# A change to a kernel

A Trainium2 kernel in raw Bass. Each change is traced through the code before it is run; then its result is given, and at the end why.

## The inputs

From the reference program:

~~~python
kernel_name = 'mk_perceiver_d4_seqx_r4_c803b6'
~~~

The reference program's inputs, by name, type and shape:

~~~text
x: float32 [2, 256, 256]
ctx_1024: float32 [2, 4096, 256]
L0_xattn_Wk: float32 [256, 256]
L0_xattn_Wv: float32 [256, 256]
L0_xattn_bv: float32 [256]
L0_xattn_Wq: float32 [256, 256]
L0_xattn_bq: float32 [256]
L0_xattn_Wo: float32 [256, 256]
L0_xattn_bo: float32 [256]
L0_attn_Wq: float32 [256, 256]
L0_attn_bq: float32 [256]
L0_attn_Wk: float32 [256, 256]
L0_attn_bk: float32 [256]
L0_attn_Wv: float32 [256, 256]
L0_attn_bv: float32 [256]
L0_attn_dist_emb: float32 [1023, 16]
L0_ffn_w_router: float32 [256, 8]
L0_ffn_w_up: float32 [7, 256, 1024]
L0_ffn_w_gate: float32 [7, 256, 1024]
L0_ffn_w_down: float32 [7, 1024, 256]
L0_ffn_ws_up: float32 [256, 1024]
L0_ffn_ws_gate: float32 [256, 1024]
L0_ffn_ws_down: float32 [1024, 256]
L1_xattn_ln_m_g: float32 [256]
L1_xattn_ln_m_b: float32 [256]
L1_xattn_ln_l_g: float32 [256]
L1_xattn_ln_l_b: float32 [256]
L1_xattn_Wq: float32 [256, 1024]
L1_xattn_Wkv: float32 [256, 2048]
L1_xattn_Wout: float32 [1024, 256]
L1_attn_Wq: float32 [256, 256]
L1_attn_Wk: float32 [256, 256]
L1_attn_Wv: float32 [256, 256]
L1_attn_Wo: float32 [256, 256]
L1_attn_Wbet: float32 [256, 16]
L1_attn_Wf: float32 [256, 16]
L1_attn_norm_w: float32 [256]
L1_ffn_Wg: float32 [256, 8]
L1_ffn_bg: float32 [8]
L1_ffn_W1: float32 [8, 256, 1024]
L1_ffn_b1: float32 [8, 1024]
L1_ffn_W2: float32 [8, 1024, 256]
L1_ffn_b2: float32 [8, 256]
L2_xattn_Wq: float32 [256, 256]
L2_xattn_bq: float32 [256]
L2_xattn_Wk: float32 [256, 256]
L2_xattn_bk: float32 [256]
L2_xattn_Wv: float32 [256, 256]
L2_xattn_bv: float32 [256]
L2_xattn_Wo: float32 [256, 256]
L2_xattn_bo: float32 [256]
L2_attn_ln1_g: float32 [256]
L2_attn_ln1_b: float32 [256]
L2_attn_Wqkv: float32 [256, 768]
L2_attn_bqkv: float32 [768]
L2_attn_Wo: float32 [256, 256]
L2_attn_bo: float32 [256]
L2_attn_ln2_g: float32 [256]
L2_attn_ln2_b: float32 [256]
L2_attn_W1: float32 [256, 1024]
L2_attn_b1: float32 [1024]
L2_attn_W2: float32 [1024, 256]
L2_attn_b2: float32 [256]
L2_ffn_expert_embeddings: float32 [8, 256]
L2_ffn_first_linear: float32 [8, 512, 256]
L2_ffn_second_linear: float32 [8, 256, 512]
L3_xattn_Wq: float32 [256, 256]
L3_xattn_bq: float32 [256]
L3_xattn_Wk: float32 [256, 256]
L3_xattn_bk: float32 [256]
L3_xattn_Wv: float32 [256, 256]
L3_xattn_bv: float32 [256]
L3_xattn_Wo: float32 [256, 256]
L3_xattn_bo: float32 [256]
L3_attn_W_in: float32 [1024, 256]
L3_attn_conv_w: float32 [512, 4]
L3_attn_conv_b: float32 [512]
L3_attn_W_x: float32 [96, 512]
L3_attn_W_dt: float32 [512, 64]
L3_attn_b_dt: float32 [512]
L3_attn_A_log: float32 [512, 16]
L3_attn_D_param: float32 [512]
L3_attn_W_out: float32 [256, 512]
L3_ffn_gate_w: float32 [16, 256]
L3_ffn_ws_in: float32 [256, 256]
L3_ffn_vs_in: float32 [256, 256]
L3_ffn_ws_out: float32 [256, 256]
L3_ffn_e_win: float32 [16, 256, 128]
L3_ffn_e_vin: float32 [16, 256, 128]
L3_ffn_e_wout: float32 [16, 128, 256]
~~~

## The kernel

This version passes the check below. Parts that the changes do not touch are left out, as marked.

~~~python
import itertools
from contextlib import ExitStack, contextmanager
import numpy as np
import concourse.bass as bass
from concourse import mybir
ALU = mybir.AluOpType
ACT = mybir.ActivationFunctionType
F32 = mybir.dt.float32
BF16 = mybir.dt.bfloat16
U32 = mybir.dt.uint32
AX = mybir.AxisListType.X
P = 128
# ... lines 13 to 16 left out
T = B * S
TT = T // P
# ... lines 19 to 35 stand in the diff
class Tensors:
    def __init__(self, nc):
        self.nc, self.held = nc, ExitStack()
    def __enter__(self):
        return self
    def __exit__(self, *said):
        return self.held.__exit__(*said)
# ... lines 43 to 49 stand in the diff
    with Tensors(nc) as t, stage(nc, name + "_load", name + "_stats", name + "_var", name + "_std", name + "_rstd", name + "_normed",
                                 name + "_turned") as (block, load, stats_done, var_done, std_done, rstd_done, normed, turned):
# ... lines 52 to 56 left out
        if dstT is not None:
            flip = t.ps(name + "_flip", [P, 2, KC, 512])
        if gain is not None:
            gb = t.sb(name + "_gb", [P, 2, KC])
            @block.sync
            def _(sp):
                sp.dma_start(gb[:, 0, :], gain).then_inc(load, 16)
                sp.dma_start(gb[:, 1, :], shift).then_inc(load, 16)
                if fetch is not None:
                    fetch(sp)
        elif fetch is not None:
            @block.sync
            def _(sp):
                fetch(sp)
# ... lines 71 to 86 left out
        def _(pe):
            if dstT is not None:
                for i in range(TT):
                    pe.wait_ge(normed, i + 1)
                    for c in range(KC):
                        m = nc.tensor.transpose(flip[:, i // HT, c, i % HT * P:(i % HT + 1) * P], dst[:, i, c * P:(c + 1) * P], k.ident[:, :])
                    m.then_inc(turned, 1)
# ... lines 94 to 109 left out
    held = Ahead(t, name, 1 + (bias is not None))
    held.w = t.sb(name + "_w", [P, chunks, D])
    held.b = t.sb(name + "_b", [P, D]) if bias is not None else None
# ... lines 113 to 116 left out
    held.issue = issue
    return held
def transpose_tokens(nc, k, src, dst, name, chunks=KC):
    with Tensors(nc) as t, stage(nc, name + "_turned", name + "_copied") as (block, turned, copied):
        flip = t.ps(name + "_flip", [P, 2, T])
        @block.tensor
        def _(pe):
            turn_chunks(nc, k, pe, src, flip, chunks, turned, copied)
        @block.scalar
        def _(act):
            copy_chunks(nc, act, flip, dst, chunks, turned, copied)
def turn_chunk(nc, k, pe, src, flip, c, turned, copied):
    if c >= 2:
        pe.wait_ge(copied, c - 1)
# ... lines 131 to 133 left out
def turn_chunks(nc, k, pe, src, flip, chunks, turned, copied):
    for c in range(chunks):
        turn_chunk(nc, k, pe, src, flip, c, turned, copied)
def copy_chunks(nc, act, flip, dst, chunks, turned, copied):
    for c in range(chunks):
# ... lines 139 to 145 stand in the diff
        srcT = t.sb(name + "_T", [P, chunks, T])
        flip = t.ps(name + "_flip", [P, 2, T])
        out = t.ps(name + "_o", [P, TT, 512])
        here, loads = (load, 16 + 16 * (bias is not None)) if held is None else (held.here, held.need)
        if held is None:
            @block.sync
            def _(sp):
                sp.dma_start(wt[:, :, :], w).then_inc(load, 16)
                if bias is not None:
                    sp.dma_start(br[:, :], bias).then_inc(load, 16)
        @block.tensor
        def _(pe):
            for c in range(chunks + 1):
                if c < chunks:
                    turn_chunk(nc, k, pe, src, flip, c, turned, copied)
                if c == 1:
                    pe.wait_ge(here, loads)
                if c >= 1:
                    pe.wait_ge(copied, c)
# ... lines 165 to 170 left out
        def _(act):
            copy_chunks(nc, act, flip, srcT, chunks, turned, copied)
        @block.vector
        def _(dve):
            if bias is not None:
                dve.wait_ge(here, loads)
                nc.vector.tensor_tensor(k.X[:, :, :], k.X[:, :, :], br[:, :].unsqueeze(1).broadcast_to([P, TT, D]), ALU.add).then_inc(summed, 1)
                dve.wait_ge(summed, 1)
            for i in range(TT):
# ... lines 180 to 186 stand in the diff
        here, loads = (load, 16 + 16 * (bias is not None)) if held is None else (held.here, held.need)
        if held is None:
            @block.sync
            def _(sp):
                sp.dma_start(wt[:, :, :], w).then_inc(load, 16)
                if bias is not None:
                    sp.dma_start(br[:, :], bias).then_inc(load, 16)
        @block.tensor
        def _(pe):
            pe.wait_ge(here, loads)
            for i in range(TT):
                for c in range(chunks):
                    m = nc.tensor.matmul(out[:, i, 0:D], srcT[:, c, i * P:(i + 1) * P], wt[:, c, :],
                                         start=(c == 0), stop=(c == chunks - 1))
                m.then_inc(mm, 1)
        @block.vector
        def _(dve):
            if bias is not None:
                dve.wait_ge(here, loads)
                for i in range(TT):
                    last = nc.vector.tensor_tensor(k.X[:, i, :], k.X[:, i, :], br[:, :], ALU.add)
                last.then_inc(summed, 1)
# ... lines 209 to 212 left out
def context_attention_one_head(nc, k, d):
# ... lines 214 to 220 left out
    with Tensors(nc) as t:
        w_load, more_load = t.sem("l0_w_load"), t.sem("l0_more_load")
        loads = [t.sem(f"l0_load{x}") for x in range(4)]
        rows_loads = [t.sem(f"l0_rows{x}") for x in range(4)]
# ... lines 225 to 235 left out
        with Tensors(nc) as u:
# ... lines 237 to 260 left out
            with Tensors(nc) as v, stage(nc, "l0q_mm", "l0q_ev", "l0q_spread", "l0q_vo_mm") as (block, mm, ev, spread, vo_mm):
# ... lines 262 to 264 left out
                def _(sp):
                    fetch_more(sp)
# ... lines 267 to 285 left out
                def _(pool):
                    nc.gpsimd.memset(V1[:, :, D:D + 1], 1.0)
                    for j in range(1, NB, 2):
                        pool.wait_ge(loads[j // (NB // 4)], 16)
                        nc.gpsimd.tensor_copy(cTb[:, :, j * 512:(j + 1) * 512], cT[:, 0, :, j * 512:(j + 1) * 512])
                @block.scalar
                def _(act):
                    act.wait_ge(w_load, 48)
                    for m in range(KC):
                        act.wait_ge(mm, m + 1)
                        nc.scalar.activation(qT[:, m, :], ps[:, m, :], ACT.Identity, bias=bq[:, m:m + 1]).then_inc(ev, 1)
                    for m in range(KC):
                        act.wait_ge(mm, KC + m + 1)
                        nc.scalar.copy(QK[:, m, :], ps[:, KC + m, :]).then_inc(ev, 1)
# ... lines 300 to 302 left out
                def _(dve):
                    for j in range(0, NB, 2):
                        dve.wait_ge(loads[j // (NB // 4)], 16)
                        nc.vector.tensor_copy(cTb[:, :, j * 512:(j + 1) * 512], cT[:, 0, :, j * 512:(j + 1) * 512])
                    for m in range(KC):
                        dve.wait_ge(ev, KC + m + 1)
                        nc.vector.tensor_copy(qkb[:, m, :], QK[:, m, :])
                    dve.wait_ge(more_load, 96)
                    for c in range(KC):
                        nc.vector.tensor_copy(bvs[:, c, :], bv[:, c:c + 1].broadcast_to([P, P])).then_inc(spread, 1)
# ... lines 313 to 319 stand in the diff
            pk = u.sb("l0_pk", [P, B, QT, NB])
# ... lines 321 to 334 left out
            def _(sp):
                def keep(b, q):
                    n = NB * b + q
                    sp.wait_ge(copied, KC * (n + 1))
                    sp.dma_start(k.normedT[b][:, :, q * 512:(q + 1) * 512], flat[:, n % 2, :, :]).then_inc(stored[n % 2], 16)
                for x in range(4):
                    sp.dma_start(V1[:, tiles[x], 0:D], d["ctx_rows"][0][:, tiles[x], :]).then_inc(rows_loads[x], 16)
# ... lines 342 to 357 left out
            def _(pool):
                pool.wait_ge(peaks, NP)
                for j in range(NB):
                    pool.wait_ge(loads[j // (NB // 4)], 32)
                    nc.gpsimd.tensor_copy(cTb[:, :, j * 512:(j + 1) * 512], cT[:, 1, :, j * 512:(j + 1) * 512]).then_inc(casts, 1)
# ... lines 363 to 522 left out
            def _(act):
                for c in range(KC):
                    act.wait_ge(turned, c + 1)
                    nc.scalar.copy(OT[:, c, :], flip[:, c, :]).then_inc(copied, 1)
            @block.vector
            def _(dve):
                nc.vector.tensor_tensor(k.X[:, :, :], k.X[:, :, :], bvo[:, :].unsqueeze(1).broadcast_to([P, TT, D]), ALU.add).then_inc(summed, 1)
                dve.wait_ge(summed, 1)
                for i in range(TT):
                    dve.wait_ge(mm, i + 1)
                    nc.vector.tensor_tensor(k.X[:, i, :], out[:, i, 0:D], k.X[:, i, :], ALU.add)
def linear_T(nc, k, srcT, dstT, w, name, bias=None, out_chunks=KC, in_chunks=KC):
    with Tensors(nc) as t, stage(nc, name + "_load", name + "_mm", name + "_ev") as (block, load, mm, ev):
        wt = t.sb(name + "_w", [P, in_chunks, out_chunks * P])
        bt = t.sb(name + "_b", [P, out_chunks])
        ps = t.ps(name + "_ps", [P, 2, T])
        loads = 16 + 16 * (bias is not None)
        @block.sync
        def _(sp):
            sp.dma_start(wt[:, :, :], w).then_inc(load, 16)
            if bias is not None:
                sp.dma_start(bt[:, :], bias).then_inc(load, 16)
# ... lines 545 to 555 left out
        def _(act):
            act.wait_ge(load, loads)
            for m in range(out_chunks):
                act.wait_ge(mm, m + 1)
                if bias is not None:
                    nc.scalar.activation(dstT[:, m, :], ps[:, m % 2, :], ACT.Identity, bias=bt[:, m:m + 1]).then_inc(ev, 1)
                else:
                    nc.scalar.copy(dstT[:, m, :], ps[:, m % 2, :]).then_inc(ev, 1)
# ... lines 564 to 571 left out
class NarrowContext:
    LAYERS = ("L2x", "L3x")
    CHUNK, CRING, SRING = 512, 4, 3
    NCH, PER = CTX // CHUNK, CHUNK // P
    PIECES = list(itertools.product(range(B), range(2), range(CTX // 512)))
    SEMS = "c_here0 c_here1 c_here2 c_here3 mm read1 read2 read3 v_mm v_ev part1 part2 out0 out1 out2 v_out0 v_out1 v_out2".split()
    def __init__(self, nc, k, d, t):
# ... lines 579 to 581 left out
        self.w_here = t.sem("n_w_here0"), t.sem("n_w_here1")
        k.keys, k.values = {}, {}
        for pre in self.LAYERS:
# ... lines 585 to 593 left out
        for l, pre in enumerate(self.LAYERS):
            sp.dma_start(self.bias[:, l, :], self.d[pre + "_b2"][0][:, 1, :]).then_inc(self.w_here[l], 16)
            sp.dma_start(self.w[:, l, :, :, :], self.d[pre + "_w3"][0][:, 1:3]).then_inc(self.w_here[l], 16)
def context_share(nc, k, d, cx, first, last, sems):
    (c_here0, c_here1, c_here2, c_here3, mm, read1, read2, read3, v_mm, v_ev, part1, part2, out0, out1, out2, v_out0, v_out1, v_out2) = sems
    c_here, outs, v_outs = (c_here0, c_here1, c_here2, c_here3), (out0, out1, out2), (v_out0, v_out1, v_out2)
    CRING, SRING, CHUNK, PER = cx.CRING, cx.SRING, cx.CHUNK, cx.PER
# ... lines 601 to 604 left out
        return sum(b for b, _, _ in mine[:q])
# ... lines 606 to 706 left out
def narrow_attention(nc, k, d, pre, KPd, Vd, OT):
# ... lines 708 to 716 left out
    NCH, PER = CTX // CHUNK, CHUNK // P
# ... lines 718 to 723 left out
    with Tensors(nc) as u, stage(nc, *[pre + "_" + n for n in names]) as (block, *sems):
# ... lines 725 to 729 left out
        bias = u.sb(pre + "_b", [P, KC])
# ... lines 731 to 814 left out
        def _(pool):
            nc.gpsimd.memset(vst[:, :, :, :, hd:VW], 1.0).then_inc(ones_in, 1)
            pool.wait_ge(ones_in, 1)
            nc.gpsimd.memset(KS[ONE:ONE + 1, 0, :, :], 1.0).then_inc(ones_rows, 1)
            pool.wait_ge(ones_rows, 1)
            nc.gpsimd.memset(KS[ONE:ONE + 1, 1, :, :], 1.0).then_inc(ones_rows, 1)
# ... lines 821 to 1060 left out
    for n, pre in (("L2_xattn_", "L2x"), ("L3_xattn_", "L3x")):
# ... lines 1062 to 1065 left out
def latent_attention(nc, k, d, pre, OT):
# ... lines 1067 to 1077 left out
    names = ("c_load0 c_load1 c_load2 c_load3 latents nt_here wq_load wk_load wv_load q_mm q_ev tile_mm tile_ev k_cast peaks peak_read peak rows row_in "
             "scored exps averaged sum_dve sum_pool den o_done chain").split()
    with Tensors(nc) as t:
# ... lines 1081 to 1086 left out
        with stage(nc, pre + "_fill", pre + "_fill1") as (block, _u, _v):
            @block.gpsimd
            def _(pool):
                nc.gpsimd.memset(mrow[:, :, :, :], 0.0)
        with nc.Fori(0, B) as b:
            with Tensors(nc) as u, stage(nc, *[pre + "_" + n for n in names]) as (block, *sems):
                (c_load0, c_load1, c_load2, c_load3, latents, nt_here, wq_load, wk_load, wv_load, q_mm, q_ev, tile_mm, tile_ev, k_cast, peaks, peak_read, peak, rows, row_in,
                 scored, exps, averaged, sum_dve, sum_pool, den, o_done, chain) = sems
                c_loads = (c_load0, c_load1, c_load2, c_load3)
                CL = CTX // 4
                w = u.sb(pre + "_w", [P, 3, KC, D])
# ... lines 1098 to 1326 left out
                def _(dve):
# ... lines 1328 to 1348 left out
                    def take_rows(g, m):
                        dve.wait_ge(rows, KC * g + m + 1)
                        for h in range(2):
                            row = slice(64 * h, 64 * h + 1)
# ... lines 1353 to 1403 left out
def experts(nc, k, pieces, name, n_experts, chunks, body, kind, weights, b1=None):
# ... lines 1405 to 1410 left out
    with nc.Fori(0, n_experts // body) as it, Tensors(nc) as t:
        with stage(nc, *[name + f"_load{i}" for i in range(PIECES)], name + "_w", name + "_in", name + "_act", name + "_hid",
# ... lines 1413 to 1431 left out
            def _(sp):
                if b1 is not None:
                    sp.dma_start(bt[:, :], b1[it]).then_inc(w_here, 16)
                for p in range(PIECES):
                    sp.dma_start(wt[:, p, :], pieces[it * PIECES + p]).then_inc(loads[p], 16)
            @block.gpsimd
            def _(pool):
                nc.gpsimd.tensor_copy(wi[:, :, :], weights[:, :, bass.ds(it * body, body)]).then_inc(w_here, 1)
# ... lines 1440 to 1484 left out
            def _(dve):
                dve.wait_ge(w_here, 17 if b1 is not None else 1)
# ... lines 1487 to 1504 left out
                    dve.wait_ge(added, TT * done)
# ... lines 1506 to 1512 stand in the diff
        ex = t.sb(name + "_ex", [P, TT, E])
# ... lines 1514 to 1524 left out
        here, LOADS = (loaded.here, loaded.loads) if K2 else (held.here, held.need)
        @block.tensor
        def _(pe):
            pe.wait_ge(here, LOADS)
# ... lines 1529 to 1545 left out
        def _(act):
            if kind == "sigmoid_top4":
                act.wait_ge(mm, 1)
                nc.scalar.activation(lg[:, :, :], ps[:, :, :], ACT.Sigmoid).then_inc(act_done, 1)
            else:
                act.wait_ge(shifted, 1)
                nc.scalar.activation(ex[:, :, :], ex[:, :, :], ACT.Exp).then_inc(act_done, 1)
# ... lines 1553 to 1631 left out
def layer0_ff(nc, k, d):
    E, CH, MT, RING = 8, 8, 10, 3
    PER = CH // 2
# ... lines 1635 to 1639 left out
    with Tensors(nc) as t:
# ... lines 1641 to 1645 left out
        small, cleared = t.sem(name + "_small"), t.sem(name + "_cleared")
        s_here = [t.sem(name + f"_s_here{p}") for p in range(PER)]
        with stage(nc, name + "_zero", name + "_pre1") as (block, zeroed, _v):
            @block.vector
            def _(dve):
                nc.vector.memset(zeros[:, :], 0.0).then_inc(zeroed, 1)
            @block.sync
            def _(sp):
                sp.dma_start(wr[:, :, :], d["f0r_wr"]).then_inc(small, 16)
                sp.dma_start(tri[:, :], d["tri_below"]).then_inc(small, 16)
                sp.dma_start(dump[:, :], d["f0_dump"]).then_inc(small, 16)
                for p in range(PER):
                    sp.dma_start(ws[:, p, :], d["f0_pieces"][(E - 1) * PER + p]).then_inc(s_here[p], 16)
                sp.wait_ge(zeroed, 1)
                sp.dma_start(xs[0:SLOTS].rearrange("(p j) f -> p (j f)", j=MT), zeros[:, :]).then_inc(cleared, 16)
# ... lines 1661 to 1667 stand in the diff
            t_here = (t_here0, t_here1, t_here2)
            wt = t.sb(name + "_wt", [P, RING * PER, PW])
# ... lines 1670 to 1726 left out
            def _(pool):
                pool.wait_ge(cleared, 16)
                pool.wait_ge(slots, 1)
                for i in range(TT):
                    pool.indirect_dma_start(xs, bass.IndirectOffsetOnAxis(to_slot[:, i:i + 1], 0), k.N[:, i, :], None).then_inc(moved, 16)
                pool.wait_ge(y_out, 16 * MT)
                for i in range(TT):
                    pool.indirect_dma_start(Z[:, i, :], None, ys, bass.IndirectOffsetOnAxis(of_slot[:, i:i + 1], 0)).then_inc(back, 16)
# ... lines 1735 to 1901 left out
def slot_loads(nc, t, d, name, E, kind):
    loaded = Kernel()
    loaded.wr = t.sb(name + "_wr", [P, KC, E])
    loaded.tri = t.sb(name + "_tri", [P, P])
    loaded.bg = t.sb(name + "_bg", [P, E])
    loaded.here = t.sem(name + "_here")
    loaded.loads = 32 + 16 * (kind == "capacity_slots")
# ... lines 1909 to 1913 left out
    loaded.issue = issue
    return loaded
def layer1_ff(nc, k, d):
    E, CH, CAP = 8, 8, -(-12 * T * 2 // 80)
    CW, TAIL = 160, 32
    RING, PER = 6, CH // 2
# ... lines 1920 to 1923 left out
    with Tensors(nc) as t:
        W = t.sb("f1_W", [P, TT, E])
        pos = t.sb("f1_pos", [P, TT, E])
        loaded = slot_loads(nc, t, d, "f1r", E, "capacity_slots")
# ... lines 1928 to 1931 left out
        pieces = [t.sem(name + f"_piece{e}") for e in range(E)]
        small, biased = t.sem(name + "_small"), t.sem(name + "_biased")
        def load_expert(sp, e):
            slot = slice(e % RING * PER, (e % RING + 1) * PER)
            sp.dma_start(wt[:, slot, :], d["f1_pieces"][e * PER:(e + 1) * PER].rearrange("x p w -> p x w")).then_inc(pieces[e], 16)
        with stage(nc, name + "_pre", name + "_pre1") as (block, _u, _v):
            @block.sync
            def _(sp):
                loaded.issue(sp)
                sp.dma_start(bt[:, :], d["f1_b1"]).then_inc(small, 16)
                sp.dma_start(iota[:, :], d["slot_iota"]).then_inc(small, 16)
                load_expert(sp, 0)
# ... lines 1944 to 1950 stand in the diff
            XT = t.sb(name + "_XT", [P, KC, E * CAP])
# ... lines 1952 to 1963 left out
            def _(sp):
                for e in range(1, RING):
                    load_expert(sp, e)
                sp.dma_start(Y[:, E:KT, :], d["f1_b2"]).then_inc(biased, 16)
                for e in range(RING, E):
                    sp.wait_ge(tail_mm, 1)
                    load_expert(sp, e)
# ... lines 1971 to 2124 left out
def layer2_ff(nc, k, d):
    E, CH, CAP = 8, 4, T // 8
    PER, PW, KT = CH // 2, 2 * (KC * P + D), E // 2
    name = "f2e"
    with Tensors(nc) as t:
        W = t.sb("f2_W", [P, TT, E])
        pos = t.sb("f2_pos", [P, TT, E])
        loaded = slot_loads(nc, t, d, "f2r", E, "capacity_tokens")
        wt = t.sb(name + "_wt", [P, E * PER, PW])
        iota = t.sb(name + "_iota", [P, CAP])
        pieces = [t.sem(name + f"_piece{e}") for e in range(E)]
        small = t.sem(name + "_small")
        def load_expert(sp, e):
            sp.dma_start(wt[:, e * PER:(e + 1) * PER, :],
                         d["f2_pieces"][e * PER:(e + 1) * PER].rearrange("x p w -> p x w")).then_inc(pieces[e], 16)
        with stage(nc, name + "_pre", name + "_pre1") as (block, _u, _v):
            @block.sync
            def _(sp):
                loaded.issue(sp)
                sp.dma_start(iota[:, :], d["slot_iota"][:, 0:CAP]).then_inc(small, 16)
                load_expert(sp, 0)
# ... lines 2146 to 2152 stand in the diff
            XT = t.sb(name + "_XT", [P, KC, E * CAP])
            hT = t.sb(name + "_h", [P, E, CH, CAP])
# ... lines 2155 to 2160 left out
            def _(sp):
                for e in range(1, E):
                    load_expert(sp, e)
            @block.gpsimd
            def _(pool):
                pool.wait_ge(marked, 1)
                nc.gpsimd.tensor_tensor(GW[:, :, :, :], G[:, :, :, :], W[:, :, :].unsqueeze(3).broadcast_to([P, TT, E, CAP]),
                                        ALU.mult).then_inc(weighted, 1)
            @block.tensor
            def _(pe):
                def up(e):
                    pe.wait_ge(pieces[e], 16)
# ... lines 2173 to 2252 left out
        held = Ahead(t, "f3r", 1)
        held.wr = t.sb("f3r_wr", [P, KC, 16])
# ... lines 2255 to 2260 left out
def expert_layouts(a, i, rows, cols, spread):
    def pieces(ins, w_out):
        e, _, h = ins[0].shape
# ... lines 2264 to 2288 left out
    a["f3_pieces"] = pieces([with_shared(i[n + "e_vin"], halves(i[n + "vs_in"])), with_shared(i[n + "e_win"], halves(i[n + "ws_in"]))],
# ... lines 2290 to 2293 left out
def latent_weights(t, d, pre):
    held = Kernel()
    held.w = t.sb(pre + "_w3", [P, 3, KC, D])
    held.bqk = t.sb(pre + "_bqk", [P, 2, KC])
    held.bv = t.sb(pre + "_bv", [P, D])
    held.loads = q_load, k_load, v_load = [t.sem(pre + "_" + n + "_load") for n in "qkv"]
# ... lines 2300 to 2305 left out
        sp.dma_start(held.bv[:, :], d[pre + "_bv"]).then_inc(v_load, 16)
# ... lines 2307 to 2313 stand in the diff
        psT = t.ps(pre + "_psT", [P, 2 * KC, T])
        psv = t.ps(pre + "_psv", [P, TT, 512])
        if fetch is not None:
            @block.sync
            def _(sp):
                fetch(sp)
        @block.tensor
        def _(pe):
            for n in range(2):
                pe.wait_ge(loads[n], 32)
                for m in range(KC):
# ... lines 2325 to 2327 left out
                    i.then_inc(qk_mm, 1)
            pe.wait_ge(v_load, 32)
            for i in range(TT):
                for c in range(KC):
                    m = nc.tensor.matmul(psv[:, i, 0:D], k.NT[:, c, i * P:(i + 1) * P], w[:, 2, c, :], start=(c == 0), stop=(c == KC - 1))
                m.then_inc(v_mm, 1)
        @block.scalar
        def _(act):
            for n, dst in enumerate((qT, kT)):
                act.wait_ge(loads[n], 32)
                for m in range(KC):
                    act.wait_ge(qk_mm, n * KC + m + 1)
                    nc.scalar.activation(dst[:, m, :], psT[:, n * KC + m, :], ACT.Identity, bias=bqk[:, n, m:m + 1])
        @block.vector
        def _(dve):
            nc.vector.memset(V[:, :, D:D + HD16], 0.0)
            dve.wait_ge(v_load, 32)
            for i in range(TT):
                dve.wait_ge(v_mm, i + 1)
                nc.vector.tensor_tensor(V[:, i, 0:D], psv[:, i, 0:D], bv[:, :], ALU.add)
def attention_tables(t, d, pre, relative):
    held = Ahead(t, pre + "_tables", 2)
    held.mask = t.sb(pre + "_mask", [P, HPC16])
    held.table = t.sb(pre + "_emb", [P, 2, 512]) if relative else t.sb(pre + "_causal", [P, QT, S])
    def issue(sp):
        sp.dma_start(held.mask[:, :], d["mask16"]).then_inc(held.here, 16)
        sp.dma_start(held.table[:, :, :], d["rel_emb" if relative else "causal"]).then_inc(held.here, 16)
    held.issue = issue
    return held
def self_attention(nc, k, d, pre, held, qT, kT, V, O, relative):
# ... lines 2358 to 2364 left out
    def where(n):
        b, n = divmod(n, NH)
        c, r = n // HPC, n % 2
# ... lines 2368 to 2374 stand in the diff
            qz = u.sb(pre + "_qz", [P, MR, S])
            load, mask = held.here, held.mask
# ... lines 2377 to 2619 left out
def layer0_self(nc, k, d):
    k.rel_scratch = nc.dram_tensor("offset_rows", (NH, 4, P, 3 * P), F32, kind="Internal").ap()
    with Tensors(nc) as t:
# ... lines 2623 to 2630 left out
def add_to(nc, dst, src, name):
    with stage(nc, name + "_unused", name + "_unused1") as (block, _u, _v):
        @block.vector
        def _(dve):
            nc.vector.tensor_tensor(dst[:, :, :], dst[:, :, :], src[:, :, :], ALU.add)
def rotation_ahead(t, d, name):
    held = Ahead(t, name, 2)
    held.rot = t.sb(name + "_r", [P, P])
    held.tab = t.sb(name + "_tab", [P, 2, T])
    def issue(sp):
        sp.dma_start(held.rot[:, :], d["rope_swap"]).then_inc(held.here, 16)
        sp.dma_start(held.tab[:, :, :], d["rope_tables"]).then_inc(held.here, 16)
# ... lines 2643 to 2649 stand in the diff
        @block.tensor
        def _(pe):
            pe.wait_ge(load, 32)
            for n, xT in enumerate(both):
                for c in range(KC):
                    nc.tensor.matmul(ps[:, n, c, :], rot[:, :], xT[:, c, :], start=True, stop=True).then_inc(mm, 1)
        @block.vector
        def _(dve):
            dve.wait_ge(load, 32)
            for n, xT in enumerate(both):
                for c in range(KC):
                    dve.wait_ge(mm, n * KC + c + 1)
                    nc.vector.tensor_tensor(tmp[:, n, c, :], ps[:, n, c, :], tab[:, 1, :], ALU.mult).then_inc(ca, 1)
                    nc.vector.tensor_tensor(xT[:, c, :], xT[:, c, :], tab[:, 0, :], ALU.mult).then_inc(cb, 1)
                for c in range(KC):
                    dve.wait_ge(ca, (n + 1) * KC)
                    dve.wait_ge(cb, (n + 1) * KC)
                    nc.vector.tensor_tensor(xT[:, c, :], xT[:, c, :], tmp[:, n, c, :], ALU.add)
def layer2_self(nc, k, d):
    with Tensors(nc) as t:
# ... lines 2670 to 2672 left out
            def _(dve):
                nc.vector.tensor_copy(X0[:, :, :], k.X[:, :, :])
        W = t.sb("s2_W", [P, TT, 1])
        b2 = t.sb("s2_b2", [P, D])
        b2_load = t.sem("s2_b2_load")
        with Tensors(nc) as u:
# ... lines 2679 to 2685 left out
            def fetch_more(sp):
                wo.issue(sp)
                sp.dma_start(b2[:, :], d["s2_b2"]).then_inc(b2_load, 16)
# ... lines 2689 to 2694 left out
            latent_projections(nc, k, d, "s2", weights, qT, kT, V, fetch=fetch_more)
            rotate(nc, k, turns, (qT, kT), "s2r")
# ... lines 2697 to 2703 stand in the diff
                dve.wait_ge(b2_load, 16)
                nc.vector.tensor_tensor(X0[:, :, :], X0[:, :, :], b2[:, :].unsqueeze(1).broadcast_to([P, TT, D]), ALU.add)
        experts(nc, k, d["s2_pieces"], "s2e", 1, 8, 1, "gelu_erf", W, b1=d["s2_b1"])
        add_to(nc, k.X, X0, "s2a")
def self_layouts(a, i, rows, cols, spread):
# ... lines 2709 to 2720 left out
    for x in "12":
        a["s2_g" + x], a["s2_h" + x] = cols(i[n + f"ln{x}_g"]), cols(i[n + f"ln{x}_b"])
# ... lines 2723 to 2748 left out
ROW = 3 * HD16 + C8
# ... lines 2750 to 2756 stand in the diff
        ga = t.sb("b_gates", [P, 2, NB, C8])
# ... lines 2758 to 2791 left out
        def _(pe):
            share.products(pe, cx.w_here)
        @block.gpsimd
        def _(pool):
            nc.gpsimd.memset(H[:, :, :, :], 0.0).then_inc(zeroed, 1)
            pool.wait_ge(load, 64)
            for s in range(C8):
                nc.gpsimd.tensor_tensor(qp[:, s, :, s:C8, :], Q[:, :, s:C8, :],
                                        K[:, :, s, :].unsqueeze(2).broadcast_to([P, NB, C8 - s, HD16]), ALU.mult).then_inc(prod, 1)
        @block.scalar
        def _(act):
            for n in range(share.turns):
                if n == share.turns // 2:
                    act.wait_ge(zeroed, 3)
                    nc.scalar.copy(pk[:, :, C8, 0:HD16], E[:, :, C8 - 1, 0].unsqueeze(2).broadcast_to([P, NB, HD16])).then_inc(done, 1)
                share.reads(act, n)
# ... lines 2808 to 2861 left out
        load = (load0, load1, load2, load3)
        share = context_share(nc, k, d, cx, first, last, shared)
        rows = t.sb("e_rows", [P, NB, C8 + 1, ROW])
# ... lines 2865 to 2900 left out
        def _(pe):
            share.products(pe)
# ... lines 2903 to 2956 left out
def layer1_self(nc, k, d):
    heads = nc.dram_tensor("delta_heads", (3, B, NH, S, HD16), F32, kind="Internal").ap()
    gates = nc.dram_tensor("delta_gates", (2, B, NH, S), F32, kind="Internal").ap()
    with Tensors(nc) as t:
# ... lines 2961 to 2964 left out
        load, nw_load = t.sem("d_load"), t.sem("g_load")
        cx = NarrowContext(nc, k, d, t)
        wo = projection_ahead(t, "dp", d, "d_wo")
        def fetch(sp):
# ... lines 2969 to 2975 stand in the diff
            v = u.sb("d_v", [P, TT, D])
# ... lines 2977 to 2982 left out
            def _(sp):
                cx.load_weights(sp)
                sp.dma_start(nw[:, :], d["d_norm_w"]).then_inc(nw_load, 16)
# ... lines 2986 to 3028 left out
            def _(dve):
# ... lines 3030 to 3040 left out
                dve.wait_ge(root, 1)
                nc.vector.reciprocal(nrm[:, :, :], nrm[:, :, :]).then_inc(root, 1)
                dve.wait_ge(root, 2)
# ... lines 3044 to 3049 left out
        with Tensors(nc) as u:
            cx.room(u)
            FIRST = 12
# ... lines 3053 to 3059 stand in the diff
            @block.tensor
            def _(pe):
                for i in range(QT):
                    for x in range(VL):
                        m = nc.tensor.transpose(ps[:, i, x, :], oA[:, i * P:(i + 1) * P, x], k.ident[:, :])
                    m.then_inc(turned, 1)
            @block.vector
            def _(dve):
                links = [0]
                def link(i):
                    links[0] += 1
                    i.then_inc(chain, 1)
                    dve.wait_ge(chain, links[0])
# ... lines 3073 to 3090 left out
            def _(act):
                act.wait_ge(root, 1)
                nc.scalar.activation(ms[:, :, :], ms[:, :, :], ACT.Sqrt).then_inc(root, 1)
        project_tokens(nc, k, O, None, "dp", held=wo)
def layer3_self(nc, k, d):
# ... lines 3096 to 3099 left out
    with Tensors(nc) as t:
# ... lines 3101 to 3110 left out
        in_load, dt_load = t.sem("m_in_load"), t.sem("m_dt_load")
        def fetch(sp):
            sp.dma_start(w[:, :, :], d["m_win"]).then_inc(in_load, 16)
# ... lines 3114 to 3120 stand in the diff
            @block.sync
            def _(sp):
                sp.dma_start(wx[:, :, :], d["m_wx"]).then_inc(dt_load, 16)
                sp.dma_start(wdt[:, :], d["m_wdt"]).then_inc(dt_load, 16)
                wo.issue(sp)
            @block.tensor
            def _(pe):
                pe.wait_ge(in_load, 48)
                for m in range(2 * DC):
                    if m >= 2:
                        pe.wait_ge(ev, m - 1)
                    for c in range(KC):
                        i = nc.tensor.matmul(ps[:, m % 2, :], w[:, c, m * P:(m + 1) * P], k.NT[:, c, :], start=(c == 0), stop=(c == KC - 1))
                    i.then_inc(mm, 1)
            @block.scalar
            def _(act):
                for m in range(2 * DC):
                    act.wait_ge(mm, m + 1)
                    if m < DC:
                        nc.scalar.copy(xp[:, m, :, KW - 1:KW - 1 + S], ps[:, m % 2, :].rearrange("p (b s) -> p b s", b=B)).then_inc(ev, 1)
                    else:
                        nc.scalar.activation(zs[:, m - DC, :], ps[:, m % 2, :], ACT.Silu).then_inc(ev, 1)
                        act.wait_ge(conv, KW * (m - DC + 1))
                        nc.scalar.activation(xc[:, m - DC, :], cv[:, (m - DC) % 2, :], ACT.Silu, bias=par[:, m - DC, 0:1]).then_inc(xc_done, 1)
                act.wait_ge(in_load, 48)
                nc.scalar.activation(A[:, :, :], A[:, :, :], ACT.Exp)
            @block.vector
            def _(dve):
                nc.vector.memset(xp[:, :, :, 0:KW - 1], 0.0).then_inc(zero, 1)
                dve.wait_ge(zero, 1)
                dve.wait_ge(in_load, 48)
                for m in range(DC):
                    dve.wait_ge(ev, m + 1)
                    if m >= 2:
                        dve.wait_ge(xc_done, m - 1)
                    o = cv[:, m % 2, :].rearrange("p (b s) -> p b s", b=B)
                    for j in range(KW):
                        tap = par[:, m, 3 + j:4 + j]
                        if j == 0:
                            i = nc.vector.tensor_scalar(o, xp[:, m, :, 0:S], tap, None, ALU.mult)
                        else:
# ... lines 3162 to 3168 stand in the diff
            inv = u.sb("n_inv", [P, DC, T])
            px = u.ps("n_px", [XD, T])
            pd = u.ps("n_pd", [P, DC, T])
            @block.tensor
            def _(pe):
                pe.wait_ge(dt_load, 32)
# ... lines 3175 to 3177 left out
                pe.wait_ge(ev, 1)
                for c in range(DC):
                    nc.tensor.matmul(pd[:, c, :], wdt[:, c * P:(c + 1) * P], dbl[0:R, :], start=True, stop=True).then_inc(dmm, 1)
            @block.scalar
            def _(act):
                act.wait_ge(mm, 1)
                nc.scalar.copy(dbl[:, :], px[:, :]).then_inc(ev, 1)
                act.wait_ge(pre, 2)
                nc.scalar.activation(e[:, :, :], e[:, :, :], ACT.Exp, scale=-1.0).then_inc(expd, 1)
                act.wait_ge(pre, 3)
                nc.scalar.activation(ln[:, :, :], w1[:, :, :], ACT.Ln).then_inc(expd, 1)
                act.wait_ge(expd, 2)
# ... lines 3190 to 3215 left out
        with Tensors(nc) as u, stage(nc, "o_dx", "o_rows", "o_crow", "o_abar", "o_seg", "o_bu", "o_scan", "o_prod", "o_sum", "o_chain") as (
# ... lines 3217 to 3268 left out
            def _(dve):
# ... lines 3270 to 3288 left out
                nc.vector.tensor_tensor(y[:, :, :], py[:, :, :], y[:, :, :], ALU.add).then_inc(chain, 1)
                dve.wait_ge(chain, DC + 1)
# ... lines 3291 to 3308 left out
class Kernel:
# ... lines 3310 to 3315 stand in the diff
        k.N = t.sb("N", [P, TT, D])
# ... lines 3317 to 3323 left out
        with stage(nc, "x_load", "unused") as (block, load, _unused):
            @block.sync
            def _(sp):
                sp.dma_start(k.X[:, :, :], d["x"]).then_inc(load, 16)
                sp.dma_start(k.ident[:, :], d["ident"]).then_inc(load, 16)
                sp.dma_start(k.iota[:, :], d["iota16"]).then_inc(load, 16)
                sp.dma_start(k.twos[:, :], d["twos"]).then_inc(load, 16)
                sp.wait_ge(load, 64)
            @block.gpsimd
            def _(pool):
                nc.gpsimd.memset(k.onesb[:, :], 1.0)
                nc.gpsimd.memset(k.ones[:, :], 1.0)
            @block.vector
            def _(dve):
                dve.wait_ge(load, 64)
                nc.vector.tensor_scalar(k.less[:, :], k.ident[:, :], -1.0, None, ALU.mult)
# ... lines 3340 to 3342 left out
        with stage(nc, "stored", "unused2") as (block, stored, _unused):
            @block.sync
# ... lines 3345 to 3350 stand in the diff
    def cols(v):
# ... lines 3352 to 3379 left out
~~~

## The check

Each version is built for the chip and then run in the instruction-level simulator with its race detector on. The run must end, and the outputs must be finite and agree with the reference within bounds. A version can fail by a data race, a semaphore race, a deadlock, NaN or inf, wrong values, a read of memory that it has not written, or a refusal by the build. The simulator fills memory that was never written with NaN and refuses most reads of bytes that still belong to an earlier tile. The race detector takes semaphore waits and drains, with what follows from them, as order. Queue order serves between TensorE's matmuls and transposes, except in the row-tile case below; on another engine it does not order a compute instruction's write after an earlier compute instruction's read, whatever the distance. It also counts as data races, when nothing orders them, two engines on one PSUM bank and 32-partition quadrant, reads included; two matmuls from different row tiles of one tiling mode into one bank and quadrant; and two Pool instructions in which different Q7 cores both read or both write the same 16 partitions, the cores being counted from each operand's start partition. A wait on an engine's compute instruction covers its earlier compute instructions. Most reads of SBUF or PSUM bytes last written under another tensor's name are refused, padding included.

## Change 1, to the kernel above

~~~diff
--- before.py
+++ after.py
@@ -19,17 +19,28 @@
 QT = S // P
 CTX = 4096
 NH = 16
+ROOM = 38
+NUMBERS = {}
+class Numbers:
+    def __init__(self, nc):
+        self.all = sorted(nc.free_semaphores)
+        assert self.all == list(range(self.all[0], self.all[0] + len(self.all)))
+        self.rows = self.all[0:ROOM], self.all[ROOM:2 * ROOM]
+        self.lasting = iter(self.all[2 * ROOM:])
+        self.stages = 0
 @contextmanager
-def stage(nc, *names, also=()):
+def stage(nc, *names):
+    numbers = NUMBERS["now"]
+    row = numbers.rows[numbers.stages % 2]
+    numbers.stages += 1
     with ExitStack() as held:
-        sems = [held.enter_context(nc.semaphore(n)) for n in names]
+        sems = [held.enter_context(nc.semaphore(n, num=row[i])) for i, n in enumerate(names)]
         with nc.Block(no_gpsimd_drain=True) as block:
             yield (block, *sems)
-        numbers = sorted(s.num for s in (*sems, *also))
-        starts = [n for n in numbers if n - 1 not in numbers]
-        runs = [range(n, next(m for m in range(n, n + len(numbers) + 1) if m not in numbers)) for n in starts]
-        for run in runs:
-            nc.all_engine_barrier(sems_to_clear=run)
+            @block.gpsimd
+            def _(pool):
+                pool.drain()
+        nc.gpsimd.sem_clear(range(row[0], row[0] + len(names)))
 class Ahead:
     def __init__(self, t, name, loads):
         self.here, self.need = t.sem(name + "_here"), 16 * loads
@@ -43,7 +54,7 @@
     def sb(self, name, shape, dt=F32):
         return self.held.enter_context(self.nc.sbuf_tensor(name, shape, dt))
     def sem(self, name):
-        return self.held.enter_context(self.nc.semaphore(name))
+        return self.held.enter_context(self.nc.semaphore(name, num=next(NUMBERS["now"].lasting)))
     def ps(self, name, shape, dt=F32):
         return self.held.enter_context(self.nc.psum_tensor(name, shape, dt))
 def layer_norm(nc, k, src, dst, name, dstT=None, gain=None, shift=None, eps=1e-5, fetch=None):
@@ -139,7 +150,7 @@
         act.wait_ge(turned, c + 1)
         nc.scalar.copy(dst[:, c, :], flip[:, c % 2, :]).then_inc(copied, 1)
 def project_tokens(nc, k, src, w, name, chunks=KC, bias=None, held=None):
-    with Tensors(nc) as t, stage(nc, name + "_load", name + "_turned", name + "_copied", name + "_mm", name + "_sum", also=() if held is None else (held.here,)) as (
+    with Tensors(nc) as t, stage(nc, name + "_load", name + "_turned", name + "_copied", name + "_mm", name + "_sum") as (
             block, load, turned, copied, mm, summed):
         wt = t.sb(name + "_w", [P, chunks, D]) if held is None else held.w
         br = t.sb(name + "_b", [P, D]) if held is None else held.b
@@ -180,7 +191,7 @@
                 dve.wait_ge(mm, i + 1)
                 nc.vector.tensor_tensor(k.X[:, i, :], out[:, i, 0:D], k.X[:, i, :], ALU.add)
 def project_residual(nc, k, srcT, w, name, chunks=KC, bias=None, held=None):
-    with Tensors(nc) as t, stage(nc, name + "_load", name + "_mm", name + "_sum", also=() if held is None else (held.here,)) as (block, load, mm, summed):
+    with Tensors(nc) as t, stage(nc, name + "_load", name + "_mm", name + "_sum") as (block, load, mm, summed):
         wt = t.sb(name + "_w", [P, chunks, D]) if held is None else held.w
         br = t.sb(name + "_b", [P, D]) if held is None else held.b
         out = t.ps(name + "_o", [P, TT, 512])
@@ -313,7 +324,7 @@
                     dve.wait_ge(vo_mm, 1)
                     nc.vector.tensor_tensor(bvo[:, :], pvo[:, KC, 0:D], bo[:, :], ALU.add)
         names = "casts peaks peak_read diag scored exps averaged divided normed stat var root rooted norm turned copied stored0 stored1".split()
-        with Tensors(nc) as u, stage(nc, *["l0_" + n for n in names], also=(w_load, more_load, *loads, *rows_loads)) as (block, *sems):
+        with Tensors(nc) as u, stage(nc, *["l0_" + n for n in names]) as (block, *sems):
             (casts, peaks, peak_read, diag, scored, exps, averaged, divided, normed, stat, var, root, rooted, norm, turned, copied,
              stored0, stored1) = sems
             stored = (stored0, stored1)
@@ -1506,7 +1517,7 @@
                 add_expert(done)
 def route(nc, k, d, name, E, kind, W, capacity=0, pos=None, loaded=None, held=None):
     K2 = kind in ("capacity_slots", "capacity_tokens")
-    with Tensors(nc) as t, stage(nc, name + "_load", name + "_mm", name + "_chain", name + "_act", name + "_shifted", name + "_choices", also=() if held is None else (held.here,)) as (
+    with Tensors(nc) as t, stage(nc, name + "_load", name + "_mm", name + "_chain", name + "_act", name + "_shifted", name + "_choices") as (
             block, load, mm, chain, act_done, shifted, choices):
         wr = loaded.wr if K2 else held.wr
         lg = t.sb(name + "_lg", [P, TT, E])
@@ -1661,7 +1672,7 @@
         layer_norm(nc, k, k.X, k.N, "f0n", k.NT)
         names = ("routed ranked chain shifted exped choices slots tiles x_in0 x_in1 turned turn_ev t_here0 t_here1 t_here2 s_mm s_act s_hid "
                  "s_down s_added t_mm t_act t_hid t_down y_ev y_out").split()
-        with stage(nc, *[name + "_" + n for n in names], also=(small, cleared, k.moved, k.back, *s_here)) as (block, *sems):
+        with stage(nc, *[name + "_" + n for n in names]) as (block, *sems):
             (routed, ranked, chain, shifted, exped, choices, slots, tiles, x_in0, x_in1, turned, turn_ev, t_here0, t_here1, t_here2, s_mm, s_act, s_hid,
              s_down, s_added, t_mm, t_act, t_hid, t_down, y_ev, y_out) = sems
             moved, back = k.moved, k.back
@@ -1944,7 +1955,7 @@
         layer_norm(nc, k, k.X, k.N, "f1n", k.NT)
         route(nc, k, d, "f1r", E, "capacity_slots", W, capacity=CAP, pos=pos, loaded=loaded)
         names = "marked weighted gath gath_act gath_dve up_mm gelu down_mm tail_mm y_ev turned turn_ev out_mm".split()
-        with stage(nc, *[name + "_" + n for n in names], also=(loaded.here, *pieces, small, biased)) as (block, *sems):
+        with stage(nc, *[name + "_" + n for n in names]) as (block, *sems):
             (marked, weighted, gath, gath_act, gath_dve, up_mm, gelu, down_mm, tail_mm, y_ev, turned, turn_ev, out_mm) = sems
             G = t.sb(name + "_G", [P, TT, E, CW])
             GL = t.sb(name + "_GL", [P, TT, E, TAIL])
@@ -2146,7 +2157,7 @@
         layer_norm(nc, k, k.X, k.N, "f2n", k.NT)
         route(nc, k, d, "f2r", E, "capacity_tokens", W, capacity=CAP, pos=pos, loaded=loaded)
         names = "marked weighted gath gath_act gath_dve up_mm hid down_mm y_ev turned turn_ev out_mm".split()
-        with stage(nc, *[name + "_" + n for n in names], also=(loaded.here, *pieces, small)) as (block, *sems):
+        with stage(nc, *[name + "_" + n for n in names]) as (block, *sems):
             (marked, weighted, gath, gath_act, gath_dve, up_mm, hid, down_mm, y_ev, turned, turn_ev, out_mm) = sems
             G = t.sb(name + "_G", [P, TT, E, CAP])
             GW = t.sb(name + "_GW", [P, TT, E, CAP])
@@ -2307,7 +2318,7 @@
     held.issue = issue
     return held
 def latent_projections(nc, k, d, pre, held, qT, kT, V, fetch=None):
-    with Tensors(nc) as t, stage(nc, pre + "qk_mm", pre + "v_mm", also=held.loads) as (block, qk_mm, v_mm):
+    with Tensors(nc) as t, stage(nc, pre + "qk_mm", pre + "v_mm") as (block, qk_mm, v_mm):
         loads = held.loads
         v_load = loads[2]
         w, bqk, bv = held.w, held.bqk, held.bv
@@ -2368,7 +2379,7 @@
         return b, c * HPC + n % HPC // 2 + HPC // 2 * r, c, r
     with Tensors(nc) as u:
         names = "masked scaled_keys rel_dve rel_act rel out0 out1 out2 out3 add0 add1 add2 add3 add4 add5 add6 add7 scored summed peak expd turned pT_done av evicted flipped chain scaled added".split()
-        with stage(nc, *[pre + "_" + n for n in names], also=(held.here,)) as (block, *sems):
+        with stage(nc, *[pre + "_" + n for n in names]) as (block, *sems):
             (masked, scaled_keys, rel_dve, rel_act, rel, out0, out1, out2, out3, add0, add1, add2, add3, add4, add5, add6, add7, scored, summed, peak, expd, turned,
              pT_done, av, evicted, flipped, chain, scaled, added) = sems
             outs, adds = (out0, out1, out2, out3), (add0, add1, add2, add3, add4, add5, add6, add7)
@@ -2643,7 +2654,7 @@
     held.issue = issue
     return held
 def rotate(nc, k, held, both, name):
-    with Tensors(nc) as t, stage(nc, name + "_mm", name + "_a", name + "_b", also=(held.here,)) as (block, mm, ca, cb):
+    with Tensors(nc) as t, stage(nc, name + "_mm", name + "_a", name + "_b") as (block, mm, ca, cb):
         load, rot, tab = held.here, held.rot, held.tab
         tmp = t.sb(name + "_tmp", [P, 2, KC, T])
         ps = t.ps(name + "_ps", [P, 2, KC, T])
@@ -2697,7 +2708,7 @@
             self_attention(nc, k, d, "s2", tables, qT, kT, V, O, False)
             project_tokens(nc, k, O, None, "s2p", bias=True, held=wo)
         layer_norm(nc, k, k.X, k.N, "s2m", k.NT, gain=d["s2_g2"], shift=d["s2_h2"])
-        with stage(nc, "s2_b2_unused", "s2_b2_unused1", also=(b2_load,)) as (block, _u, _v):
+        with stage(nc, "s2_b2_unused", "s2_b2_unused1") as (block, _u, _v):
             @block.vector
             def _(dve):
                 nc.vector.memset(W[:, :, :], 1.0)
@@ -2750,7 +2761,7 @@
 def delta_blocks(nc, k, d, heads, gates, packed, own, cx, last):
     NB = GROUP // C8
     NG = S // GROUP
-    with Tensors(nc) as t, stage(nc, "b_load", "b_zero", "b_chain", "b_prod", "b_used", "b_done", "b_out", *["bn_" + n for n in cx.SEMS], also=cx.w_here) as (
+    with Tensors(nc) as t, stage(nc, "b_load", "b_zero", "b_chain", "b_prod", "b_used", "b_done", "b_out", *["bn_" + n for n in cx.SEMS]) as (
             block, load, zeroed, chain, prod, used, done, stored, *shared):
         share = context_share(nc, k, d, cx, 0, last, shared)
         qkv = t.sb("b_qkv", [P, 3, NB, C8, HD16])
@@ -2969,7 +2980,7 @@
             sp.dma_start(w[:, :, :, :], d["d_w3"]).then_inc(load, 16)
             sp.dma_start(wg[:, :, :], d["d_wg"]).then_inc(load, 16)
         layer_norm(nc, k, k.X, k.N, "dn", k.NT, fetch=fetch)
-        with Tensors(nc) as u, stage(nc, "d_mm", "d_gmm", "d_silu", "d_sq", "d_root", "d_gate", "d_ready", "d_vready", "d_out", also=(load,)) as (
+        with Tensors(nc) as u, stage(nc, "d_mm", "d_gmm", "d_silu", "d_sq", "d_root", "d_gate", "d_ready", "d_vready", "d_out") as (
                 block, mm, gmm, silu, sq, root, gate, ready, vready, stored):
             q = u.sb("d_q", [P, TT, D])
             kk = u.sb("d_k", [P, TT, D])
@@ -3053,7 +3064,7 @@
             delta_blocks(nc, k, d, heads, gates, packed, own, cx, FIRST)
             delta_chunks(nc, k, d, packed, own, oA, cx, FIRST, len(cx.PIECES))
         O = t.sb("d_O", [P, TT, D])
-        with Tensors(nc) as u, stage(nc, "g_turned", "g_copied", "g_chain", "g_root", also=(nw_load,)) as (block, turned, copied, chain, root):
+        with Tensors(nc) as u, stage(nc, "g_turned", "g_copied", "g_chain", "g_root") as (block, turned, copied, chain, root):
             sqr = u.sb("g_sq", [P, TT, D])
             ms = u.sb("g_ms", [P, TT, NH])
             ps = u.ps("g_ps", [P, QT, VL, P])
@@ -3114,7 +3125,7 @@
             sp.dma_start(par[:, :, :], d["m_par"]).then_inc(in_load, 16)
             sp.dma_start(A[:, :, :], d["m_A_log"]).then_inc(in_load, 16)
         layer_norm(nc, k, k.X, k.N, "mn", k.NT, fetch=fetch)
-        with Tensors(nc) as u, stage(nc, "m_mm", "m_ev", "m_zero", "m_conv", "m_xc_done", also=(in_load,)) as (block, mm, ev, zero, conv, xc_done):
+        with Tensors(nc) as u, stage(nc, "m_mm", "m_ev", "m_zero", "m_conv", "m_xc_done") as (block, mm, ev, zero, conv, xc_done):
             xp = u.sb("m_xp", [P, DC, B, KW - 1 + S])
             cv = u.sb("m_cv", [P, 2, T])
             ps = u.ps("m_ps", [P, 2, T])
@@ -3162,7 +3173,7 @@
                             i = nc.vector.scalar_tensor_tensor(o, xp[:, m, :, j:j + S], tap, o, ALU.mult, ALU.add)
                         i.then_inc(conv, 1)
                         dve.wait_ge(conv, KW * m + j + 1)
-        with Tensors(nc) as u, stage(nc, "n_mm", "n_ev", "n_dmm", "n_pre", "n_exp", "n_chain", also=(dt_load,)) as (block, mm, ev, dmm, pre, expd, chain):
+        with Tensors(nc) as u, stage(nc, "n_mm", "n_ev", "n_dmm", "n_pre", "n_exp", "n_chain") as (block, mm, ev, dmm, pre, expd, chain):
             e = u.sb("n_e", [P, DC, T])
             w1 = u.sb("n_w1", [P, DC, T])
             ln = u.sb("n_ln", [P, DC, T])
@@ -3310,6 +3321,7 @@
     pass
 def program(nc, d, out):
     k = Kernel()
+    NUMBERS["now"] = Numbers(nc)
     with Tensors(nc) as t:
         k.moved, k.back = t.sem("rows_moved"), t.sem("rows_back")
         k.X = t.sb("X", [P, TT, D])
@@ -3345,6 +3357,8 @@
             def _(sp):
                 sp.dma_start(out.rearrange("b (i p) f -> p (b i) f", p=P), k.X[:, :, :]).then_inc(stored, 16)
                 sp.wait_ge(stored, 16)
+    numbers = NUMBERS["now"].all
+    nc.all_engine_barrier(sems_to_clear=range(numbers[0], numbers[-1] + 1))
 def layouts(inp):
     def rows(w):
         return np.ascontiguousarray(np.asarray(w).reshape(-1, P, np.asarray(w).shape[-1]).transpose(1, 0, 2))
~~~

### Trace

1. Hunks in order.
- `stage`: `also` is dropped. Names take explicit numbers from one of two 38-number rows, chosen by `numbers.stages % 2`. The closing `all_engine_barrier(sems_to_clear=run)` becomes a `pool.drain()` inside the block and a `nc.gpsimd.sem_clear(...)` after it.
- `Tensors.sem`: takes `next(NUMBERS["now"].lasting)`, numbers from position 76 upward, never returned.
- `project_tokens`, `project_residual`, `l0`, `route`, `f0e`, `f1e`, `f2e`, `latent_projections`, `self_attention`, `rotate`, `s2_b2`, `delta_blocks`, the two `d_`/`g_` stages, and the `m_`/`n_` stages: `also=` is removed.
- `program`: `NUMBERS["now"]` is built before the first semaphore, and one barrier at the end clears every number.
- No tile, PSUM bank, shape or compute operand changes.

2. Does each stage's name list fit in 38? `self_attention`: masked, scaled_keys, rel_dve, rel_act, rel (5), out0-3 (9), add0-7 (17), then scored, summed, peak, expd, turned, pT_done, av, evicted, flipped, chain, scaled, added, giving 29. `delta_blocks`: 7 + 18 = 25. `latent_attention`: c_load0-3 (4), latents, nt_here, wq_load, wk_load, wv_load (9), q_mm, q_ev, tile_mm, tile_ev, k_cast (14), peaks, peak_read, peak, rows, row_in (19), scored, exps, averaged, sum_dve, sum_pool, den, o_done, chain (27). `f0e` has 26. The lists of `narrow_attention`, `delta_chunks` and `experts` are left out in part, so their counts cannot be formed. Every printed list fits.

3. Do the lasting numbers run out? Printed allocations: 2 for moved and back, 10 in layer 0 context attention, 6 in `layer0_ff`, 1 + 8 + 2 = 11 in `layer1_ff`, 1 + 8 + 1 = 10 in `layer2_ff`, 3 per `latent_weights`, and one per `Ahead`. That is some 60 or 70. The Trainium skill's overview page gives 256 semaphores per NeuronCore. With 76 in rows, 180 are left less whatever the builder reserved. No shortage shows.

4. Is any lasting semaphore reused with a stale count, now that it is not cleared by its stage? Each `t.sem` call draws a new number, so `held.here` of `wo` starts at 0 and `wait_ge(here, loads)` reads only its own DMAs. `k.moved` and `k.back` are created once; the printed user is `layer0_ff`, once. The `Ahead` and `slot_loads` objects are created outside any printed loop. A stale count could arise only for a lasting name used inside a `Fori`, and the printed names in `experts` come from `stage`. Nothing found here.

5. Does the data order between consecutive stages survive the lost barrier? The passing code had both the `nc.Block` exit and the extra barrier. Pool was exempt from the block's drain by `no_gpsimd_drain=True`; `pool.drain()` now stands as the last Pool instruction in the block, so writes such as `nc.gpsimd.memset(k.onesb[:, :], 1.0)` have finished before Pool joins the exit. The PSUM page says a drain waits for the engine to be idle. Later stages reading `k.onesb` are therefore covered, provided the block exit joins the engines, which its drain option implies.

6. Straight-line row reuse. Stage 0 uses row 0, for example 0..1 for `x_load`, `unused`. After its exit, Pool clears row 0. Meanwhile the other engines start stage 1 on row 1, disjoint numbers, so a late clear of row 0 touches nothing in use. Pool must issue that clear before it reaches stage 1's exit. Stage 2 uses row 0 again and begins only past stage 1's exit, hence past the clear. A middle pair, `f1r` then `f1e`, follows the same alternation. The last stage, `stored`, is followed by the final full barrier. The scheme rests on one fact: two successive executions of a stage must never use the same row.

7. Does that fact hold in loops? `numbers.stages += 1` is Python and runs once while the body is built. In `latent_attention` the code is:
`with nc.Fori(0, B) as b:` / `with Tensors(nc) as u, stage(nc, *[pre + "_" + n for n in names]) as (block, *sems):`
One stage is in the body, so its row is fixed, call it r. The fill stage before it is on the other row, so entry to the first trip is fine.

8. Trip b = 0: the engines raise row r, with `c_load0` reaching at least 16, `rows` reaching its count, and so on. All meet at the block exit. Pool then executes `sem_clear(range(row[0], row[0] + 27))`. SP, PE, ACT and DVE have no printed instruction after the exit and go round to trip b = 1. There SP's loads again increment `c_load0` in row r, and DVE again does `dve.wait_ge(rows, KC * g + m + 1)` on row r. No stage on the other row lies between, unlike step 6, so nothing printed orders Pool's clear before these.

9. What would happen? DVE's wait in trip 1 can be met by trip 0's leftover count, before the clear, or SP's +16 can be wiped by the clear and its waiter left hanging. The removed line `nc.all_engine_barrier(sems_to_clear=run)` held every engine until the clear. Could the loop's back edge itself hold all engines? No printed line puts a barrier there, and the Trainium skill does not say; it describes engines as separate instruction streams with their own program counters that meet only through semaphores. The suspicion stays open against the change.

10. The second loop is `with nc.Fori(0, n_experts // body) as it, Tensors(nc) as t:` in `experts`, with `with stage(nc, *[name + f"_load{i}" ...` inside, again one visible stage. For `s2e` the arguments are 1, 8, 1, giving one trip, harmless. A call of two or more trips would repeat the row: SP increments `loads[p]`, and with `b1` also `w_here`, at the start of a trip, and DVE waits `w_here` for 17 or 1, which the last trip's value already meets. This is the same fault as in step 8.

11. Is there a further risk in `@block.gpsimd` being registered a second time for blocks that already have a Pool body? Whether the builder appends is not shown; no fault is claimed on it. The same holds for whether `nc.Block` draws numbers from the free pool.

12. Weighing. Space, operand legality and numerical content are unchanged. Straight-line alternation is sound. The loops are the weak place: one traced stage means one row on consecutive trips, with Pool's clear unordered against the next trip's increments and waits. The detector would be expected to report that before any wrong value or hang matters. The remaining doubt is a barrier inside `Fori`, which would make the version pass. The forecast is a semaphore race.

Verdict before the run: it fails with a semaphore race (chance of passing: 36 in 100).

### Result

The version failed with a semaphore race.

~~~text
SemaphoreRace: SP (I-5180) increments semaphore 106:L1x_wq_load from 0 to 16 but is not ordered after Pool (I-10402), which cleared it: on hardware the increment may land before that and be discarded.
~~~

## Trying a fix

Steps 7 to 9 found it: I-10402 is Pool's `sem_clear` ending one `L1x` trip, and I-5180 is SP's next-trip increment of 106, `L1x_wq_load`. Repeated stages, including step 10's `experts`, need a clear that holds all engines; straight-line stages can keep alternating rows.

~~~diff
--- before.py
+++ after.py
@@ -29,4 +29,5 @@
         self.lasting = iter(self.all[2 * ROOM:])
         self.stages = 0
+        self.looped = False
 @contextmanager
 def stage(nc, *names):
@@ -41,5 +42,14 @@
             def _(pool):
                 pool.drain()
-        nc.gpsimd.sem_clear(range(row[0], row[0] + len(names)))
+        used = range(row[0], row[0] + len(names))
+        if numbers.looped:
+            nc.all_engine_barrier(sems_to_clear=used)
+        else:
+            nc.gpsimd.sem_clear(used)
+@contextmanager
+def repeated():
+    NUMBERS["now"].looped = True
+    yield
+    NUMBERS["now"].looped = False
 class Ahead:
     def __init__(self, t, name, loads):
@@ -1100,5 +1110,5 @@
             def _(pool):
                 nc.gpsimd.memset(mrow[:, :, :, :], 0.0)
-        with nc.Fori(0, B) as b:
+        with nc.Fori(0, B) as b, repeated():
             with Tensors(nc) as u, stage(nc, *[pre + "_" + n for n in names]) as (block, *sems):
                 (c_load0, c_load1, c_load2, c_load3, latents, nt_here, wq_load, wk_load, wv_load, q_mm, q_ev, tile_mm, tile_ev, k_cast, peaks, peak_read, peak, rows, row_in,
@@ -1420,5 +1430,5 @@
     STEPS = body * chunks
     NR = 2
-    with nc.Fori(0, n_experts // body) as it, Tensors(nc) as t:
+    with nc.Fori(0, n_experts // body) as it, repeated(), Tensors(nc) as t:
         with stage(nc, *[name + f"_load{i}" for i in range(PIECES)], name + "_w", name + "_in", name + "_act", name + "_hid",
                    name + "_out", name + "_added") as (block, *sems):
~~~

Stages in the two printed loops again end in `all_engine_barrier(sems_to_clear=...)`, the form that passed there before, so no engine starts the next trip ahead of the clear. Outside the loops Pool's clear and the two rows remain. No semaphore, tile or bank is added. The risks are a loop around a stage in left-out lines, or a later straight-line fault that this early stop hid; both look modest. Chance of passing: 83 in 100.

The patched version passed the check.

The pass confirms that a clear ordered before the next trip cures the fault in the simulator; the patched version was not run on a chip. In the two loops Pool's lone clear is given up. "need a clear that holds all engines" is too strong: any order between clear and next trip would do, such as a further stage on the other row. The printed `s2e` call makes one trip, so that loop's hunk is not proven.

## Why change 1 failed

The deciding rule is the message's: a later increment, such as the next trip's, must be ordered after the clear of its semaphore. Before the change, `nc.all_engine_barrier(sems_to_clear=run)` gave that order on every trip. A chip could be harmed too: the Trainium skill's architecture overview says that engines run in parallel and synchronize only through semaphores, so the increment can be wiped and its waiter left hanging.

The trace in hindsight. The forecast was right, and by the real cause. Steps 7 and 8 decided it. Step 9 named two events: the SP increment that the clear can wipe is the one reported; the DVE wait met by a leftover count was not. The doubt left open there, whether the loop's back edge holds all engines, is settled: it gave no order that the detector accepts.

Step 6 says that successive executions of a stage must never share a row. That is too strict: they may share one when something orders the clear before the later execution, as the barrier does in the patched version, where the trips still share one row.

Step 10's second place, `experts`, was not reported. The printed `s2e` call makes one trip; any other call is left out, so whether the hazard arises there cannot be read. Steps 2 and 3 leave counts open on left-out lines; the patched version builds with the same rows. Step 3's list also misses seven printed semaphores: two in `NarrowContext`, two in `layer1_self`, one in `layer2_self` and two in `layer3_self`.

To carry over. When a full barrier with a semaphore clear is replaced by one engine's clear and alternating semaphore sets, check each stage inside a run-time loop: the alternation is fixed when the body is built, so where the body holds an odd number of stages, such as one, the last stage of a trip and the first of the next share one set, and the next trip needs its own order after the clear.
